# A change to a kernel

A Trainium2 kernel in raw Bass. Each change is traced through the code before it is run; then its result is given, and at the end why.

## The inputs

The reference program's inputs, by name, type and shape:

~~~text
x: float32 [2, 512, 128]
ctx_768: float32 [2, 32, 96]
L0_xattn_Wq: float32 [128, 128]
L0_xattn_bq: float32 [128]
L0_xattn_Wk: float32 [128, 96]
L0_xattn_bk: float32 [128]
L0_xattn_Wv: float32 [128, 96]
L0_xattn_bv: float32 [128]
L0_xattn_Wo: float32 [128, 128]
L0_xattn_bo: float32 [128]
L0_ffn_norm_scale: float32 [128]
L0_ffn_wg: float32 [128, 16]
L0_ffn_bg: float32 [16]
L0_ffn_w1: float32 [16, 128, 256]
L0_ffn_b1: float32 [16, 256]
L0_ffn_w2: float32 [16, 128, 128]
L0_ffn_b2: float32 [16, 128]
~~~

## The kernel

This version passes the check below. Parts that the changes do not touch are left out, as marked.

~~~python
import concourse.bass as bass
from concourse import mybir
from contextlib import ExitStack
FP32 = mybir.dt.float32
FP32R = mybir.dt.float32r
BF16 = mybir.dt.bfloat16
U32 = mybir.dt.uint32
ALU = mybir.AluOpType
ACT = mybir.ActivationFunctionType
AX = mybir.AxisListType
B = 2
T = 4
P = 128
N = T * P
D = 128
C = 96
KV = 32
H = 16
HD = D // H
G = 4
HG = H // G
VW = HD + 1
E = 16
I = 128
K = 4
LAG = 4
TOP = 8
SCALE = 1.0 / float(HD) ** 0.5
EPS = 1e-5
LIMIT = 7.0
ALPHA = 1.702
GELU_AT_LIMIT = LIMIT / (1.0 + 2.718281828459045 ** (-ALPHA * LIMIT))
PACK = {}
_at = 0
for _name, _n in (("wqT", D), ("woT", D), ("ident", P), ("wg", E), ("head_mask", H), ("group_mask", HG),
# ... lines 36 to 38 left out
PACK_COLS = _at
CTX = {"wkT": (0, D), "wvT": (D, 2 * D), "ctxT": (2 * D, 2 * D + B * KV)}
CTX_COLS = 2 * D + B * KV
W1 = 2 * I
Q = 4
QUADS = E // Q
def build(nc, x, pack, ctx, rows, b2, w1, w2, b1, out):
    gate_rows = nc.dram_tensor("gate_rows", (E, B, N), FP32).ap()
    st = ExitStack()
    with st:
        def sb(name, shape, dt=FP32):
            return st.enter_context(nc.sbuf_tensor(name, shape, dt))
        def sem(name):
            return st.enter_context(nc.semaphore(name))
# ... lines 53 to 59 left out
        b1p = sb("b1p", [I, E])
        def par(name):
            return pk[:, PACK[name][0]:PACK[name][1]]
        def cpar(name):
            return cx[:, CTX[name][0]:CTX[name][1]]
        ident = par("ident")
        half = sb("half", [P, T])
        ctx4 = sb("ctx4", [C + 1, B, G, KV])
        KT = sb("KT", [D, B, KV])
        KBD = sb("KBD", [D, B, H, KV])
        VBD = sb("VBD", [P, B, G, HG, VW])
        xb = sb("xb", [P, B, T, D])
# ... lines 72 to 75 left out
        xl = sb("xl", [P, B, T, D])
        xlT = sb("xlT", [D, B, N])
        qT = sb("qT", [D, B, N])
# ... lines 79 to 106 left out
        td = sb("td", [P, B, T, K])
        te = sb("te", [P, B, T, K])
# ... lines 109 to 113 left out
        gate = sb("gate", [P, B, T, E])
# ... lines 115 to 119 left out
        NS = 4
        ge = [sb(f"ge{s}", [I, N]) for s in range(NS)]
        bt = [sb(f"bt{s}", [I, N]) for s in range(NS)]
        pg = [sb(f"pg{s}", [I, N]) for s in range(NS)]
# ... lines 124 to 126 left out
        bank = [st.enter_context(nc.psum_tensor(f"bank{i}", [P, N], FP32)) for i in range(8)]
        XT, QW = bank[0], bank[1]
        SC = bank[2:6]
        PT = bank[6:8]
        XNT = [bank[2], bank[7]]
        LGP = [bank[3], bank[6]]
        GTP = [bank[6], bank[6]]
        BST = [bank[6], bank[7]]
        ACC = bank[0:2]
        HB = bank[2:4]
        HA = bank[4:6]
        pk_in = sem("pk_in")
        x_in = [sem(f"x_in{b}") for b in range(B)]
        ctx_in = sem("ctx_in")
# ... lines 141 to 143 left out
        w1_in = [sem(f"w1_in{q}") for q in range(QUADS)]
        w2_in = [sem(f"w2_in{s}") for s in range(Q)]
        gates_in = [[sem(f"gates_in{b}{s}") for s in range(Q)] for b in range(B)]
        half_set = sem("half_set"); warm_set = sem("warm_set")
        ctx4_made = sem("ctx4_made"); kv_psum = sem("kv_psum"); kt_made = sem("kt_made")
        kbd_made = sem("kbd_made"); vbd_made = sem("vbd_made"); xb_made = sem("xb_made")
        stats_made = sem("stats_made"); mv_made = sem("mv_made"); ve_made = sem("ve_made")
        rstd_made = sem("rstd_made"); xl_made = sem("xl_made"); xlT_psum = sem("xlT_psum")
        xlT_made = sem("xlT_made"); q_psum = sem("q_psum"); q_made = sem("q_made")
# ... lines 153 to 164 left out
        gate_made = sem("gate_made"); gT_psum = sem("gT_psum"); gT_made = sem("gT_made")
        gates_out = [sem(f"gates_out{b}") for b in range(B)]
        b1p_made = sem("b1p_made")
        first_w1h = sem("first_w1h"); first_w1l = sem("first_w1l")
        w1h_made = sem("w1h_made"); w1l_made = sem("w1l_made")
        hb_psum = sem("hb_psum"); ha_psum = sem("ha_psum")
        ge_made = sem("ge_made"); bt_made = sem("bt_made"); pg_made = sem("pg_made"); sg_made = sem("sg_made")
        down_done = sem("down_done"); o_made = sem("o_made")
        out_done = [sem(f"out_done{b}") for b in range(B)]
        def raw_w1(e):
            return w1_sb[:, bass.ds(e * W1, W1)]
        block = st.enter_context(nc.Block())
        @block.sync
        def _(sp):
            sp.dma_start(x_sb[:, 0], x[0].rearrange("(p t) c -> p t c", t=T)).then_inc(x_in[0], 16)
            sp.dma_start(x_sb[:, 1], x[1].rearrange("(p t) c -> p t c", t=T)).then_inc(x_in[1], 16)
            sp.dma_start(row_sb[:, 0:D], rows[0:D].partition_broadcast(P)).then_inc(rows_in, 16)
            sp.dma_start(row_sb[:, D:D + E], rows[D:D + E].partition_broadcast(P)).then_inc(rows_in, 16)
            for q in range(QUADS):
                sp.dma_start(w1_sb[:, q * Q * W1:(q + 1) * Q * W1],
                             w1[:, q * Q * W1:(q + 1) * Q * W1]).then_inc(w1_in[q], 16)
                if q == 0:
                    for s in range(Q):
                        sp.dma_start(w2s[s][:], w2[s]).then_inc(w2_in[s], 16)
                    sp.dma_start(b1_sb[:], b1).then_inc(b1_in, 16)
                    sp.dma_start(b2_sb[:], b2).then_inc(b2_in, 16)
            for b in range(B):
                sp.wait_ge(gT_made, b + 1)
                sp.dma_start(gate_rows[:, b], gT[:, b]).then_inc(gates_out[b], 16)
                sp.wait_ge(gates_out[b], 16)
                for s in range(Q):
                    sp.dma_start(gates_sb[b][s][:], gate_rows[s, b].partition_broadcast(P)
                                 ).then_inc(gates_in[b][s], 16)
            with sp.Fori(0, QUADS - 1) as q:
                for b in range(B):
                    for s in range(Q):
                        sp.wait_ge(pg_made, q * (B * Q) + (b * Q + s + 1))
                        sp.dma_start(gates_sb[b][s][:],
                                     gate_rows[bass.ds(q * Q + (Q + s), 1), b].partition_broadcast(P)
                                     ).then_inc(gates_in[b][s], 16)
                        if b == B - 1:
                            sp.wait_ge(down_done, q * (B * Q) + (b * Q + s + 1))
                            sp.dma_start(w2s[s][:], w2[bass.ds(q * Q + (Q + s), 1)].rearrange("a i d -> (a i) d")
                                         ).then_inc(w2_in[s], 16)
            for b in range(B):
                sp.wait_ge(o_made, b + 1)
                sp.dma_start(out[:, b], o_sb[:, b]).then_inc(out_done[b], 16)
            for b in range(B):
                sp.wait_ge(out_done[b], 16)
        @block.gpsimd
        def _(pool):
            nc.gpsimd.memset(half[:], -0.5).then_inc(half_set, 1)
            pool.wait_ge(half_set, 1)
            for b in range(B):
                pool.wait_ge(ve_made, b + 1)
                nc.gpsimd.tensor_tensor(rstd[:, b], ve[:, b], half[:], ALU.pow).then_inc(rstd_made, 1)
            pool.wait_ge(rows_in, 32)
            for b in range(B):
                pool.wait_ge(x_in[b], 16)
                nc.gpsimd.tensor_tensor(xb[:, b], x_sb[:, b],
                                        row_sb[:, 0:D].unsqueeze(1).to_broadcast([P, T, D]),
                                        ALU.add).then_inc(xb_made, 1)
            pool.wait_ge(pk_in, 16)
            nc.gpsimd.tensor_copy(wgh[:], par("wg")).then_inc(wgh_made, 1)
            pool.wait_ge(wgh_made, 1)
            nc.gpsimd.tensor_tensor(wgl[:], par("wg"), wgh[:].bitcast(FP32), ALU.subtract).then_inc(wgl_made, 1)
            pool.wait_ge(w1_in[0], 16)
            for s in range(Q):
                nc.gpsimd.tensor_copy(w1h[s][:], raw_w1(s)).then_inc(first_w1h, 1)
                pool.wait_ge(first_w1h, s + 1)
                nc.gpsimd.tensor_tensor(w1l[s][:], raw_w1(s), w1h[s][:].bitcast(FP32),
                                        ALU.subtract).then_inc(first_w1l, 1)
            pool.wait_ge(b1_in, 16)
            nc.gpsimd.tensor_scalar(b1p[:], b1_sb[:, E:2 * E], 1.0, None, ALU.add).then_inc(b1p_made, 1)
            for b in range(B):
                pool.wait_ge(v2b_made, b + 1)
                nc.gpsimd.tensor_tensor(r12[:, b], v2b[:, b], half[:], ALU.pow).then_inc(r12_made, 1)
                pool.wait_ge(v2a_made, b + 1)
                nc.gpsimd.tensor_tensor(r1[:, b], v2a[:, b], half[:], ALU.pow).then_inc(r1_made, 1)
                pool.wait_ge(r1_made, b + 1)
                nc.gpsimd.tensor_tensor(mr[:, b], mv2[:, b, :, 0], r1[:, b], ALU.mult).then_inc(mr_made, 1)
                nc.gpsimd.tensor_scalar(r1p[:, b], r1[:, b], 1.0, None, ALU.add).then_inc(nmr_made, 1)
                pool.wait_ge(mr_made, b + 1)
                nc.gpsimd.tensor_scalar(nmr[:, b], mr[:, b], -1.0, None, ALU.mult).then_inc(nmr_made, 1)
        @block.vector
        def _(dve):
            def moments(b):
                dve.wait_ge(x_in[b], 16)
                for t in range(T):
                    nc.vector.bn_stats(stats[:, b, t], x_sb[:, b, t]).then_inc(stats_made, 1)
                for t in range(T):
                    dve.wait_ge(stats_made, b * T + t + 1)
                    nc.vector.bn_aggr(mv[:, b, t], stats[:, b, t]).then_inc(mv_made, 1)
                dve.wait_ge(mv_made, T * (b + 1))
                nc.vector.tensor_scalar(ve[:, b], mv[:, b, :, 1], EPS, None, ALU.add).then_inc(ve_made, 1)
            def normalise(b):
                dve.wait_ge(rstd_made, b + 1)
                for t in range(T):
                    nc.vector.tensor_scalar(xl[:, b, t], x_sb[:, b, t], mv[:, b, t, 0:1], rstd[:, b, t:t + 1],
                                            ALU.subtract, ALU.mult).then_inc(xl_made, 1)
            def maximum(n):
                dve.wait_ge(scores_psum, n + 1)
                nc.vector.tensor_reduce(mx[:, n // T, n % T], SC[n % T][:].rearrange("p (h k) -> p h k", h=H),
                                        AX.X, ALU.max).then_inc(mx_made, 1)
            def less_maximum(n):
                dve.wait_ge(mx_made, n + 1)
                nc.vector.tensor_tensor(sd[:, n // T, n % T].rearrange("p (h k) -> p h k", h=H),
                                        SC[n % T][:].rearrange("p (h k) -> p h k", h=H),
                                        mx[:, n // T, n % T].unsqueeze(2).to_broadcast([P, H, KV]),
                                        ALU.subtract).then_inc(sd_made, 1)
            def one_over_sum(n):
                dve.wait_ge(pv_psum, n + 1)
                nc.vector.reciprocal(rs[:, n // T, n % T],
                                     PT[n % 2][:, 0:H * VW].rearrange("p (h d) -> p h d", h=H)[:, :, HD]
                                     ).then_inc(rs_made, 1)
            def divide(n):
                dve.wait_ge(rs_made, n + 1)
                nc.vector.tensor_tensor(on[:, n // T, n % T].rearrange("p (h d) -> p h d", h=H),
                                        PT[n % 2][:, 0:H * VW].rearrange("p (h d) -> p h d", h=H)[:, :, 0:HD],
                                        rs[:, n // T, n % T].unsqueeze(2).to_broadcast([P, H, HD]),
                                        ALU.mult).then_inc(on_made, 1)
            def residual(b):
                dve.wait_ge(wo_psum, b + 1)
                dve.wait_ge(xb_made, b + 1)
                nc.vector.tensor_tensor(x1[:, b], QW[:].rearrange("p (t c) -> p t c", t=T), xb[:, b],
                                        ALU.add).then_inc(x1_made, 1)
                dve.wait_ge(x1_made, b + 1)
                for t in range(T):
                    nc.vector.bn_stats(stats2[:, b, t], x1[:, b, t]).then_inc(stats2_made, 1)
                for t in range(T):
                    dve.wait_ge(stats2_made, b * T + t + 1)
                    nc.vector.bn_aggr(mv2[:, b, t], stats2[:, b, t]).then_inc(mv2_made, 1)
                dve.wait_ge(mv2_made, T * (b + 1))
                nc.vector.tensor_scalar(v2b[:, b], mv2[:, b, :, 1], 1.0 + EPS, EPS * EPS, ALU.mult,
                                        ALU.add).then_inc(v2b_made, 1)
                nc.vector.tensor_scalar(v2a[:, b], mv2[:, b, :, 1], EPS, None, ALU.add).then_inc(v2a_made, 1)
            def renormalise(b):
                dve.wait_ge(r12_made, b + 1)
                for t in range(T):
                    nc.vector.tensor_scalar(xn[:, b, t], x1[:, b, t], mv2[:, b, t, 0:1], r12[:, b, t:t + 1],
                                            ALU.subtract, ALU.mult).then_inc(xn_made, 1)
            def low_part(b):
                dve.wait_ge(xh_made, b + 1)
                nc.vector.scalar_tensor_tensor(xlo[:, b], XNT[b][:], par("norm_scale"), xh[:, b].bitcast(FP32),
                                               ALU.mult, ALU.subtract).then_inc(xlo_made, 1)
            def choose(b):
                dve.wait_ge(lg_psum, b + 1)
                nc.vector.tensor_tensor(lg[:, b], LGP[b][:, 0:T * E].rearrange("p (t e) -> p t e", t=T),
                                        row_sb[:, D:D + E].unsqueeze(1).to_broadcast([P, T, E]),
                                        ALU.add).then_inc(lg_made, 1)
                dve.wait_ge(lg_made, b + 1)
                for t in range(T):
                    nc.vector.max(top[:, b, t], lg[:, b, t]).then_inc(top_made, 1)
                dve.wait_ge(top_made, T * (b + 1))
                nc.vector.tensor_tensor(td[:, b], top[:, b, :, 0:K], top[:, b, :, 0:1].to_broadcast([P, T, K]),
                                        ALU.subtract).then_inc(td_made, 1)
                for t in range(T):
                    nc.vector.max_index(idx[:, b, t], top[:, b, t], lg[:, b, t]).then_inc(idx_made, 1)
                dve.wait_ge(idx_made, T * (b + 1))
                nc.vector.tensor_copy(idf[:, b], idx[:, b, :, 0:K]).then_inc(idf_made, 1)
            def weigh(b):
                dve.wait_ge(te_made, b + 1)
                nc.vector.tensor_reduce(ts[:, b], te[:, b], AX.X, ALU.add).then_inc(ts_made, 1)
                dve.wait_ge(idf_made, b + 1)
                nc.vector.tensor_tensor(oh[:, b], par("iota").unsqueeze(1).to_broadcast([P, T * K, E]),
                                        idf[:, b].rearrange("p t k -> p (t k)").unsqueeze(2)
                                        .to_broadcast([P, T * K, E]), ALU.is_equal).then_inc(oh_made, 1)
                dve.wait_ge(ts_made, b + 1)
                nc.vector.reciprocal(tr[:, b], ts[:, b]).then_inc(tr_made, 1)
                dve.wait_ge(tr_made, b + 1)
                nc.vector.tensor_tensor(gk[:, b], te[:, b], tr[:, b].unsqueeze(2).to_broadcast([P, T, K]),
                                        ALU.mult).then_inc(gk_made, 1)
                dve.wait_ge(gk_made, b + 1)
                dve.wait_ge(oh_made, b + 1)
                nc.vector.tensor_tensor(og[:, b], oh[:, b],
                                        gk[:, b].rearrange("p t k -> p (t k)").unsqueeze(2)
                                        .to_broadcast([P, T * K, E]), ALU.mult).then_inc(og_made, 1)
                dve.wait_ge(og_made, b + 1)
                nc.vector.tensor_reduce(gate[:, b], og[:, b].rearrange("p (t k) e -> p t e k", t=T),
                                        AX.X, ALU.add).then_inc(gate_made, 1)
            def upper(n, j, e):
                dve.wait_ge(hb_psum, n + 1)
                nc.vector.tensor_scalar(bt[j % NS][:], HB[j % 2][:], b1p[:, bass.ds(e, 1)], LIMIT + 1.0,
                                        ALU.add, ALU.min).then_inc(bt_made, 1)
            def gated(n, j, q):
                dve.wait_ge(bt_made, n + 1)
                dve.wait_ge(gates_in[j // Q][j % Q], q * 16 + 16)
                nc.vector.scalar_tensor_tensor(pg[j % NS][:], bt[j % NS][:], 1.0 - LIMIT, gates_sb[j // Q][j % Q][:],
                                               ALU.max, ALU.mult).then_inc(pg_made, 1)
            def product(n, j):
                dve.wait_ge(ge_made, n + 1)
                dve.wait_ge(pg_made, n + 1)
                nc.vector.scalar_tensor_tensor(sg[j % NS][:], ge[j % NS][:], GELU_AT_LIMIT, pg[j % NS][:],
                                               ALU.min, ALU.mult).then_inc(sg_made, 1)
            nc.vector.memset(warm[:], 0.0).then_inc(warm_set, 1)
            moments(0)
            dve.wait_ge(ctx_in, 16)
            nc.vector.tensor_copy(ctx4[:], cpar("ctxT").rearrange("c (b k) -> c b k", b=B).unsqueeze(2)
                                  .to_broadcast([C + 1, B, G, KV])).then_inc(ctx4_made, 1)
            normalise(0)
            moments(1)
            dve.wait_ge(kv_psum, 1)
            nc.vector.tensor_copy(KT[:], PT[0][:, 0:B * KV].rearrange("p (b k) -> p b k", b=B)).then_inc(kt_made, 1)
            dve.wait_ge(kt_made, 1)
            dve.wait_ge(pk_in, 16)
            for b in range(B):
                nc.vector.tensor_tensor(KBD[:, b], KT[:, b].unsqueeze(1).to_broadcast([D, H, KV]),
                                        par("head_mask").unsqueeze(2).to_broadcast([D, H, KV]),
                                        ALU.mult).then_inc(kbd_made, 1)
            normalise(1)
            dve.wait_ge(kv_psum, 2)
            for b in range(B):
                for g in range(G):
                    nc.vector.tensor_tensor(
                        VBD[:, b, g, :, 0:HD],
                        PT[1][:, b * D + g * 32:b * D + g * 32 + 32].rearrange("p (j d) -> p j d", d=HD),
                        par("group_mask").unsqueeze(2).to_broadcast([P, HG, HD]), ALU.mult).then_inc(vbd_made, 1)
                nc.vector.tensor_copy(VBD[:, b, :, :, HD], par("group_mask").unsqueeze(1)
                                      .to_broadcast([P, G, HG])).then_inc(vbd_made, 1)
            for n in range(B * T + LAG):
                if n >= LAG:
                    one_over_sum(n - LAG)
# ... lines 387 to 389 left out
                    divide(n - LAG)
                if n < B * T:
                    maximum(n)
                if n == T + LAG + 1:
                    residual(0)
            dve.wait_ge(rows_in, 32)
            renormalise(0)
            residual(1)
            low_part(0)
            choose(0)
            renormalise(1)
            weigh(0)
            dve.wait_ge(b1p_made, 1)
            low_part(1)
            upper(0, 0, 0)
            upper(1, 1, 1)
            choose(1)
            gated(0, 0, 0)
            gated(1, 1, 0)
            product(0, 0)
            weigh(1)
            for j in (2, 3):
                upper(j, j, j)
                product(j - 1, j - 1)
                gated(j, j, 0)
            def step(q, k):
                n, j = q * (B * Q) + (Q + k), (Q + k) % (B * Q)
                later = k // Q
                upper(n, j, q * Q + (Q * later + j % Q))
                product(n - 1, (j - 1) % (B * Q))
                gated(n, j, q + later)
# ... lines 421 to 436 left out
        def _(act):
            act.dma_start(cx[:], ctx).then_inc(ctx_in, 16)
            act.dma_start(pk[:], pack).then_inc(pk_in, 16)
            nc.scalar.preload_act_table(ACT.Exp)
            def query(b):
                act.wait_ge(xlT_psum, b + 1)
                nc.scalar.copy(xlT[:, b], XT[:]).then_inc(xlT_made, 1)
                act.wait_ge(q_psum, b + 1)
                nc.scalar.activation(qT[:, b], QW[:], ACT.Identity, bias=par("bq")).then_inc(q_made, 1)
            def exponential(n):
                act.wait_ge(sd_made, n + 1)
                nc.scalar.activation(pr[:, n // T, n % T], sd[:, n // T, n % T], ACT.Exp,
                                     scale=SCALE).then_inc(pr_made, 1)
            def out_of_psum(n):
                act.wait_ge(pT_psum, n + 1)
                nc.scalar.copy(pT[:, n // T, n % T], PT[n % 2][:]).then_inc(pT_made, 1)
            def output(b):
                act.wait_ge(oT_psum, b + 1)
                nc.scalar.copy(oT[:, b], XT[:]).then_inc(oT_made, 1)
            def bases(b):
                act.wait_ge(nmr_made, 2 * (b + 1))
                for t in range(T):
                    nc.scalar.activation(base[:, b, t], x1[:, b, t], ACT.Identity, bias=nmr[:, b, t:t + 1],
                                         scale=r1p[:, b, t:t + 1]).then_inc(base_made, 1)
            def high_part(b):
                act.wait_ge(xnT_psum, b + 1)
                nc.scalar.activation(xh[:, b], XNT[b][:], ACT.Copy, scale=par("norm_scale")).then_inc(xh_made, 1)
            def base_out(b):
                act.wait_ge(baseT_psum, B - b)
                nc.scalar.copy(baseT[:, b], BST[b][:]).then_inc(baseT_made, 1)
            def choice(b):
                act.wait_ge(td_made, b + 1)
                nc.scalar.activation(te[:, b], td[:, b], ACT.Exp).then_inc(te_made, 1)
            def gates(b):
                act.wait_ge(gT_psum, b + 1)
                nc.scalar.copy(gT[:, b], GTP[b][0:E, :]).then_inc(gT_made, 1)
            def activate(n, j, e):
                act.wait_ge(ha_psum, n + 1)
                nc.scalar.activation(ge[j % NS][:], HA[j % 2][:], ACT.Gelu_apprx_sigmoid,
                                     bias=b1_sb[:, bass.ds(e, 1)]).then_inc(ge_made, 1)
            act.wait_ge(pk_in, 16)
            query(0)
            query(1)
            for n in range(B * T + 1):
                if n < B * T:
                    exponential(n)
                if n:
                    out_of_psum(n - 1)
                if n == B * T - 1:
                    output(0)
            output(1)
            high_part(0)
            choice(0)
            bases(0)
            high_part(1)
            gates(0)
            act.wait_ge(b1_in, 16)
            activate(0, 0, 0)
            activate(1, 1, 1)
            choice(1)
            bases(1)
            activate(2, 2, 2)
            gates(1)
            activate(3, 3, 3)
            base_out(1)
            base_out(0)
            def step(q, k):
                n, j = q * (B * Q) + (Q + k), (Q + k) % (B * Q)
                activate(n, j, q * Q + (Q * (k // Q) + j % Q))
            for q in range(1, QUADS):
                act.wait_ge(w1_in[q], 16)
            with act.Fori(0, QUADS - 1) as q:
                for k in range(B * Q):
                    step(q, k)
                    if k < Q:
                        nc.scalar.copy(w1h[k][:], raw_w1(q * Q + (Q + k))).then_inc(w1h_made, 1)
            for k in range(Q):
                step(QUADS - 1, k)
        @block.tensor
        def _(pe):
            def warm_up(count):
                for _ in range(count):
                    nc.tensor.matmul(SC[0][:], warm[:, 0:P], warm[:], start=True, stop=True)
            def project(b):
                for t in range(T):
                    pe.wait_ge(xl_made, b * T + t + 1)
                    if b and t == 0:
                        pe.wait_ge(xlT_made, b)
                    last = nc.tensor.transpose(XT[:, t * P:(t + 1) * P], xl[:, b, t], ident)
                last.then_inc(xlT_psum, 1)
            def queries(b):
                pe.wait_ge(xlT_made, b + 1)
                if b:
                    pe.wait_ge(q_made, b)
                nc.tensor.matmul(QW[:], par("wqT"), xlT[:, b], start=True, stop=True).then_inc(q_psum, 1)
            def scores(n):
                b, t = n // T, n % T
                if t == 0:
                    pe.wait_ge(q_made, b + 1)
                    pe.wait_ge(kbd_made, b + 1)
                if b:
                    pe.wait_ge(sd_made, n - T + 1)
                nc.tensor.matmul(SC[t][:], qT[:, b, t * P:(t + 1) * P], KBD[:, b].rearrange("p h k -> p (h k)"),
                                 start=True, stop=True).then_inc(scores_psum, 1)
            def transpose_probs(n):
                pe.wait_ge(pr_made, n + 1)
                if n >= 2:
                    pe.wait_ge(on_made, n - 1)
                for g in range(G):
                    last = nc.tensor.transpose(PT[n % 2][:, g * P:(g + 1) * P],
                                               pr[:, n // T, n % T, g * P:(g + 1) * P], ident)
                last.then_inc(pT_psum, 1)
            def values(n):
                pe.wait_ge(pT_made, n + 1)
                for g in range(G):
                    last = nc.tensor.matmul(PT[n % 2][:, g * HG * VW:(g + 1) * HG * VW],
                                            pT[:, n // T, n % T, g * P:(g + 1) * P],
                                            VBD[:, n // T, g].rearrange("p j d -> p (j d)"), start=True, stop=True)
                last.then_inc(pv_psum, 1)
            def transpose_output(b):
                for t in range(T):
                    pe.wait_ge(on_made, b * T + t + 1)
                    last = nc.tensor.transpose(XT[:, t * P:(t + 1) * P], on[:, b, t], ident)
                last.then_inc(oT_psum, 1)
            def combine(b):
                pe.wait_ge(oT_made, b + 1)
                if b:
                    pe.wait_ge(x1_made, b)
                for t in range(T):
                    last = nc.tensor.matmul(QW[:, t * P:(t + 1) * P], oT[:, b, t * P:(t + 1) * P], par("woT"),
                                            start=True, stop=True)
                last.then_inc(wo_psum, 1)
            def transpose_xn(b):
                for t in range(T):
                    pe.wait_ge(xn_made, b * T + t + 1)
                    last = nc.tensor.transpose(XNT[b][:, t * P:(t + 1) * P], xn[:, b, t], ident)
                last.then_inc(xnT_psum, 1)
            def transpose_base(b):
                pe.wait_ge(base_made, T * (b + 1))
                if b == 0:
                    pe.wait_ge(gT_made, 2)
                for t in range(T):
                    last = nc.tensor.transpose(BST[b][:, t * P:(t + 1) * P], base[:, b, t], ident)
                last.then_inc(baseT_psum, 1)
            def logits(b):
                pe.wait_ge(xh_made, b + 1)
                pe.wait_ge(xlo_made, b + 1)
                pe.wait_ge(wgl_made, 1)
                if b:
                    pe.wait_ge(gT_made, 1)
                for t in range(T):
                    o, c = LGP[b][:, t * E:(t + 1) * E], slice(t * P, (t + 1) * P)
                    nc.tensor.matmul(o, xh[:, b, c], wgh[:], start=True, stop=False)
                    nc.tensor.matmul(o, xlo[:, b, c], wgh[:], start=False, stop=False)
                    last = nc.tensor.matmul(o, xh[:, b, c], wgl[:], start=False, stop=True)
                last.then_inc(lg_psum, 1)
            def transpose_gates(b):
                pe.wait_ge(gate_made, b + 1)
                if b:
                    pe.wait_ge(lg_made, 2)
                for t in range(T):
                    last = nc.tensor.transpose(GTP[b][0:E, t * P:(t + 1) * P], gate[:, b, t], ident)
                last.then_inc(gT_psum, 1)
            def bias_term(b):
                pe.wait_ge(gT_made, b + 1)
                pe.wait_ge(b2_in, 16)
                pe.wait_ge(x1_made, 2)
                nc.tensor.matmul(ACC[b][:], b2_sb[:], gT[:, b], start=True, stop=False, skip_group_check=True)
            def up(n, j):
                s, b = j % Q, j // Q
                if isinstance(n, int) and n < Q:
                    pe.wait_ge(first_w1l, n + 1)
                    pe.wait_ge(lg_made, 1)
                for cols, dst, done, read in ((slice(I, 2 * I), HB[j % 2], hb_psum, bt_made),
                                              (slice(0, I), HA[j % 2], ha_psum, ge_made)):
                    if not isinstance(n, int) or n >= 2:
                        pe.wait_ge(read, n - 1)
                    nc.tensor.matmul(dst[:], w1h[s][:, cols], xh[:, b], start=True, stop=False)
                    nc.tensor.matmul(dst[:], w1h[s][:, cols], xlo[:, b], start=False, stop=False)
                    nc.tensor.matmul(dst[:], w1l[s][:, cols], xh[:, b], start=False, stop=True).then_inc(done, 1)
            def down(n, j, q, last=False):
                s, b = j % Q, j // Q
                pe.wait_ge(sg_made, n + 1)
                if b == 0:
                    pe.wait_ge(w2_in[s], q * 16 + 16)
                nc.tensor.matmul(ACC[b][:], w2s[s][:], sg[j % NS][:], start=False, stop=last,
                                 skip_group_check=True).then_inc(down_done, 1)
            pe.wait_ge(warm_set, 1)
            warm_up(5)
            pe.wait_ge(ctx_in, 16)
            pe.wait_ge(ctx4_made, 1)
            nc.tensor.matmul(PT[0][:, 0:B * KV], cpar("wkT"), cpar("ctxT"), start=True, stop=True).then_inc(kv_psum, 1)
            for b in range(B):
                last = nc.tensor.matmul(PT[1][:, b * D:(b + 1) * D], ctx4[:, b].rearrange("c g k -> c (g k)"),
                                        cpar("wvT"), start=True, stop=True)
            last.then_inc(kv_psum, 1)
            pe.wait_ge(pk_in, 16)
            project(0)
            queries(0)
            project(1)
            pe.wait_ge(vbd_made, (G + 1) * B)
            for n in range(B * T + 3):
                if n == 2:
                    queries(1)
                if n < B * T:
                    scores(n)
                if n >= 3:
                    values(n - 3)
                if 2 <= n < B * T + 2:
                    transpose_probs(n - 2)
                if n == T + LAG:
                    transpose_output(0)
                if n == T + LAG + 1:
                    combine(0)
            transpose_output(1)
            transpose_xn(0)
            combine(1)
            logits(0)
            up(0, 0)
            transpose_xn(1)
            transpose_gates(0)
            up(1, 1)
            logits(1)
            bias_term(0)
            down(0, 0, 0)
            up(2, 2)
            transpose_gates(1)
            down(1, 1, 0)
            up(3, 3)
            transpose_base(1)
            bias_term(1)
            transpose_base(0)
            def step(q, k):
                n, j = q * (B * Q) + (Q + k), (Q + k) % (B * Q)
                if k >= Q:
                    pe.wait_ge(w1l_made, q * Q + (k - Q + 1))
                up(n, j)
                down(n - 2, (j - 2) % (B * Q), q + (1 if k - 2 >= Q else 0))
# ... lines 675 to 681 left out
def kernel(x, ctx_768, L0_xattn_Wq, L0_xattn_bq, L0_xattn_Wk, L0_xattn_bk, L0_xattn_Wv, L0_xattn_bv,
# ... lines 683 to 690 left out
    x, ctx, wq, bq, wk, bk, wv, bv, wo, bo, ns, wg, bg, w1, b1, w2, b2 = a
    f = np.float32
    p = np.arange(P)
    ident = np.eye(P, dtype=f)
    head_mask = (p[:, None] // HD == np.arange(H)[None]).astype(f)
    group_mask = (p[:, None] // KV == np.arange(HG)[None]).astype(f)
# ... lines 697 to 709 left out
    args = [nc.dram_tensor(f"in_{k}", v.shape, mybir.dt.from_np(v.dtype), kind="ExternalInput").ap()
            for k, v in arrays.items()]
    out = nc.dram_tensor("out", (D, B, N), FP32, kind="ExternalOutput").ap()
# ... lines 713 to 717 left out
~~~

## The check

Each version is built for the chip and then run in the instruction-level simulator with its race detector on. The run must end, and the outputs must be finite and agree with the reference within bounds. A version can fail by a data race, a semaphore race, a deadlock, NaN or inf, wrong values, a read of memory that it has not written, or a refusal by the build. The simulator fills memory that was never written with NaN and refuses most reads of bytes that still belong to an earlier tile.

## Change 1, to the kernel above

~~~diff
--- before.py
+++ after.py
@@ -23,13 +23,15 @@
 E = 16
 I = 128
 K = 4
+WARM = (9, 1)
 LAG = 4
 TOP = 8
 SCALE = 1.0 / float(HD) ** 0.5
 EPS = 1e-5
+EULER = 2.718281828459045
 LIMIT = 7.0
 ALPHA = 1.702
-GELU_AT_LIMIT = LIMIT / (1.0 + 2.718281828459045 ** (-ALPHA * LIMIT))
+GELU_AT_LIMIT = LIMIT / (1.0 + EULER ** (-ALPHA * LIMIT))
 PACK = {}
 _at = 0
 for _name, _n in (("wqT", D), ("woT", D), ("ident", P), ("wg", E), ("head_mask", H), ("group_mask", HG),
@@ -64,8 +66,8 @@
             return cx[:, CTX[name][0]:CTX[name][1]]
         ident = par("ident")
         half = sb("half", [P, T])
+        euler = sb("euler", [P, T, K])
         ctx4 = sb("ctx4", [C + 1, B, G, KV])
-        KT = sb("KT", [D, B, KV])
         KBD = sb("KBD", [D, B, H, KV])
         VBD = sb("VBD", [P, B, G, HG, VW])
         xb = sb("xb", [P, B, T, D])
@@ -129,10 +131,13 @@
         SC = bank[2:6]
         PT = bank[6:8]
         XNT = [bank[2], bank[7]]
-        LGP = [bank[3], bank[6]]
-        GTP = [bank[6], bank[6]]
+        LGP = [bank[3], bank[7]]
+        GTP = [bank[0], bank[1]]
         BST = [bank[6], bank[7]]
+        GB = [bank[6], bank[1]]
         ACC = bank[0:2]
+        QUERY_STEPS = ((0, slice(0, N // 2), bank[0], bank[1]), (0, slice(N // 2, N), bank[4], bank[5]),
+                       (1, slice(0, N), bank[0], bank[1]))
         HB = bank[2:4]
         HA = bank[4:6]
         pk_in = sem("pk_in")
@@ -144,8 +149,8 @@
         w1_in = [sem(f"w1_in{q}") for q in range(QUADS)]
         w2_in = [sem(f"w2_in{s}") for s in range(Q)]
         gates_in = [[sem(f"gates_in{b}{s}") for s in range(Q)] for b in range(B)]
-        half_set = sem("half_set"); warm_set = sem("warm_set")
-        ctx4_made = sem("ctx4_made"); kv_psum = sem("kv_psum"); kt_made = sem("kt_made")
+        half_set = sem("half_set"); euler_set = sem("euler_set"); te1_made = sem("te1_made"); warm_set = sem("warm_set")
+        ctx4_made = sem("ctx4_made"); kv_psum = sem("kv_psum");
         kbd_made = sem("kbd_made"); vbd_made = sem("vbd_made"); xb_made = sem("xb_made")
         stats_made = sem("stats_made"); mv_made = sem("mv_made"); ve_made = sem("ve_made")
         rstd_made = sem("rstd_made"); xl_made = sem("xl_made"); xlT_psum = sem("xlT_psum")
@@ -165,6 +170,7 @@
         gate_made = sem("gate_made"); gT_psum = sem("gT_psum"); gT_made = sem("gT_made")
         gates_out = [sem(f"gates_out{b}") for b in range(B)]
         b1p_made = sem("b1p_made")
+        gb_psum = sem("gb_psum")
         first_w1h = sem("first_w1h"); first_w1l = sem("first_w1l")
         w1h_made = sem("w1h_made"); w1l_made = sem("w1l_made")
         hb_psum = sem("hb_psum"); ha_psum = sem("ha_psum")
@@ -192,7 +198,7 @@
                 sp.wait_ge(gT_made, b + 1)
                 sp.dma_start(gate_rows[:, b], gT[:, b]).then_inc(gates_out[b], 16)
                 sp.wait_ge(gates_out[b], 16)
-                for s in range(Q):
+                for s in range(0 if b else 2, Q):
                     sp.dma_start(gates_sb[b][s][:], gate_rows[s, b].partition_broadcast(P)
                                  ).then_inc(gates_in[b][s], 16)
             with sp.Fori(0, QUADS - 1) as q:
@@ -214,6 +220,10 @@
         @block.gpsimd
         def _(pool):
             nc.gpsimd.memset(half[:], -0.5).then_inc(half_set, 1)
+            nc.gpsimd.memset(euler[:], EULER).then_inc(euler_set, 1)
+            pool.wait_ge(ctx_in, 16)
+            nc.gpsimd.tensor_copy(ctx4[:], cpar("ctxT").rearrange("c (b k) -> c b k", b=B).unsqueeze(2)
+                                  .to_broadcast([C + 1, B, G, KV])).then_inc(ctx4_made, 1)
             pool.wait_ge(half_set, 1)
             for b in range(B):
                 pool.wait_ge(ve_made, b + 1)
@@ -246,6 +256,9 @@
                 nc.gpsimd.tensor_scalar(r1p[:, b], r1[:, b], 1.0, None, ALU.add).then_inc(nmr_made, 1)
                 pool.wait_ge(mr_made, b + 1)
                 nc.gpsimd.tensor_scalar(nmr[:, b], mr[:, b], -1.0, None, ALU.mult).then_inc(nmr_made, 1)
+            pool.wait_ge(euler_set, 1)
+            pool.wait_ge(td_made, 2)
+            nc.gpsimd.tensor_tensor(te[:, 1], euler[:], td[:, 1], ALU.pow).then_inc(te1_made, 1)
         @block.vector
         def _(dve):
             def moments(b):
@@ -262,6 +275,22 @@
                 for t in range(T):
                     nc.vector.tensor_scalar(xl[:, b, t], x_sb[:, b, t], mv[:, b, t, 0:1], rstd[:, b, t:t + 1],
                                             ALU.subtract, ALU.mult).then_inc(xl_made, 1)
+            def keys(b):
+                dve.wait_ge(kv_psum, 1)
+                dve.wait_ge(pk_in, 16)
+                nc.vector.tensor_tensor(KBD[:, b], PT[0][:, b * KV:(b + 1) * KV].unsqueeze(1)
+                                        .to_broadcast([D, H, KV]),
+                                        par("head_mask").unsqueeze(2).to_broadcast([D, H, KV]),
+                                        ALU.mult).then_inc(kbd_made, 1)
+            def value_blocks():
+                dve.wait_ge(kv_psum, 2)
+                nc.vector.tensor_tensor(VBD[:, :, :, :, 0:HD].rearrange("p b g j d -> p (b g) j d"),
+                                        PT[1][:, 0:B * D].rearrange("p (a j d) -> p a j d", j=HG, d=HD),
+                                        par("group_mask").unsqueeze(1).unsqueeze(3)
+                                        .to_broadcast([P, B * G, HG, HD]), ALU.mult).then_inc(vbd_made, 1)
+                nc.vector.tensor_copy(VBD[:, :, :, :, HD].rearrange("p b g j -> p (b g) j"),
+                                      par("group_mask").unsqueeze(1).to_broadcast([P, B * G, HG])
+                                      ).then_inc(vbd_made, 1)
             def maximum(n):
                 dve.wait_ge(scores_psum, n + 1)
                 nc.vector.tensor_reduce(mx[:, n // T, n % T], SC[n % T][:].rearrange("p (h k) -> p h k", h=H),
@@ -323,7 +352,7 @@
                 dve.wait_ge(idx_made, T * (b + 1))
                 nc.vector.tensor_copy(idf[:, b], idx[:, b, :, 0:K]).then_inc(idf_made, 1)
             def weigh(b):
-                dve.wait_ge(te_made, b + 1)
+                dve.wait_ge((te_made, te1_made)[b], 1)
                 nc.vector.tensor_reduce(ts[:, b], te[:, b], AX.X, ALU.add).then_inc(ts_made, 1)
                 dve.wait_ge(idf_made, b + 1)
                 nc.vector.tensor_tensor(oh[:, b], par("iota").unsqueeze(1).to_broadcast([P, T * K, E]),
@@ -348,8 +377,13 @@
                                         ALU.add, ALU.min).then_inc(bt_made, 1)
             def gated(n, j, q):
                 dve.wait_ge(bt_made, n + 1)
-                dve.wait_ge(gates_in[j // Q][j % Q], q * 16 + 16)
+                dve.wait_ge(gates_in[j // Q][j % Q], q * 16 + (0 if j < 2 else 16))
                 nc.vector.scalar_tensor_tensor(pg[j % NS][:], bt[j % NS][:], 1.0 - LIMIT, gates_sb[j // Q][j % Q][:],
+                                               ALU.max, ALU.mult).then_inc(pg_made, 1)
+            def first_gated(n):
+                dve.wait_ge(bt_made, n + 1)
+                dve.wait_ge(gb_psum, n + 1)
+                nc.vector.scalar_tensor_tensor(pg[n][:], bt[n][:], 1.0 - LIMIT, GB[n][:],
                                                ALU.max, ALU.mult).then_inc(pg_made, 1)
             def product(n, j):
                 dve.wait_ge(ge_made, n + 1)
@@ -358,29 +392,9 @@
                                                ALU.min, ALU.mult).then_inc(sg_made, 1)
             nc.vector.memset(warm[:], 0.0).then_inc(warm_set, 1)
             moments(0)
-            dve.wait_ge(ctx_in, 16)
-            nc.vector.tensor_copy(ctx4[:], cpar("ctxT").rearrange("c (b k) -> c b k", b=B).unsqueeze(2)
-                                  .to_broadcast([C + 1, B, G, KV])).then_inc(ctx4_made, 1)
             normalise(0)
+            keys(0)
             moments(1)
-            dve.wait_ge(kv_psum, 1)
-            nc.vector.tensor_copy(KT[:], PT[0][:, 0:B * KV].rearrange("p (b k) -> p b k", b=B)).then_inc(kt_made, 1)
-            dve.wait_ge(kt_made, 1)
-            dve.wait_ge(pk_in, 16)
-            for b in range(B):
-                nc.vector.tensor_tensor(KBD[:, b], KT[:, b].unsqueeze(1).to_broadcast([D, H, KV]),
-                                        par("head_mask").unsqueeze(2).to_broadcast([D, H, KV]),
-                                        ALU.mult).then_inc(kbd_made, 1)
-            normalise(1)
-            dve.wait_ge(kv_psum, 2)
-            for b in range(B):
-                for g in range(G):
-                    nc.vector.tensor_tensor(
-                        VBD[:, b, g, :, 0:HD],
-                        PT[1][:, b * D + g * 32:b * D + g * 32 + 32].rearrange("p (j d) -> p j d", d=HD),
-                        par("group_mask").unsqueeze(2).to_broadcast([P, HG, HD]), ALU.mult).then_inc(vbd_made, 1)
-                nc.vector.tensor_copy(VBD[:, b, :, :, HD], par("group_mask").unsqueeze(1)
-                                      .to_broadcast([P, G, HG])).then_inc(vbd_made, 1)
             for n in range(B * T + LAG):
                 if n >= LAG:
                     one_over_sum(n - LAG)
@@ -390,28 +404,37 @@
                     divide(n - LAG)
                 if n < B * T:
                     maximum(n)
+                if n == 0:
+                    keys(1)
+                if n == 1:
+                    normalise(1)
+                if n == 2:
+                    value_blocks()
                 if n == T + LAG + 1:
                     residual(0)
+                if n == T + LAG + 2:
+                    renormalise(0)
+            low_part(0)
+            residual(1)
             dve.wait_ge(rows_in, 32)
-            renormalise(0)
-            residual(1)
-            low_part(0)
             choose(0)
             renormalise(1)
             weigh(0)
             dve.wait_ge(b1p_made, 1)
+            upper(0, 0, 0)
             low_part(1)
-            upper(0, 0, 0)
             upper(1, 1, 1)
+            first_gated(0)
+            first_gated(1)
+            product(0, 0)
             choose(1)
-            gated(0, 0, 0)
-            gated(1, 1, 0)
-            product(0, 0)
+            upper(2, 2, 2)
+            product(1, 1)
             weigh(1)
-            for j in (2, 3):
-                upper(j, j, j)
-                product(j - 1, j - 1)
-                gated(j, j, 0)
+            upper(3, 3, 3)
+            gated(2, 2, 0)
+            product(2, 2)
+            gated(3, 3, 0)
             def step(q, k):
                 n, j = q * (B * Q) + (Q + k), (Q + k) % (B * Q)
                 later = k // Q
@@ -438,11 +461,14 @@
             act.dma_start(cx[:], ctx).then_inc(ctx_in, 16)
             act.dma_start(pk[:], pack).then_inc(pk_in, 16)
             nc.scalar.preload_act_table(ACT.Exp)
-            def query(b):
-                act.wait_ge(xlT_psum, b + 1)
-                nc.scalar.copy(xlT[:, b], XT[:]).then_inc(xlT_made, 1)
-                act.wait_ge(q_psum, b + 1)
-                nc.scalar.activation(qT[:, b], QW[:], ACT.Identity, bias=par("bq")).then_inc(q_made, 1)
+            def project_out(i):
+                b, cols, xt, _ = QUERY_STEPS[i]
+                act.wait_ge(xlT_psum, i + 1)
+                nc.scalar.copy(xlT[:, b, cols], xt[:, cols]).then_inc(xlT_made, 1)
+            def query(i):
+                b, cols, _, qw = QUERY_STEPS[i]
+                act.wait_ge(q_psum, i + 1)
+                nc.scalar.activation(qT[:, b, cols], qw[:, cols], ACT.Identity, bias=par("bq")).then_inc(q_made, 1)
             def exponential(n):
                 act.wait_ge(sd_made, n + 1)
                 nc.scalar.activation(pr[:, n // T, n % T], sd[:, n // T, n % T], ACT.Exp,
@@ -475,6 +501,8 @@
                 nc.scalar.activation(ge[j % NS][:], HA[j % 2][:], ACT.Gelu_apprx_sigmoid,
                                      bias=b1_sb[:, bass.ds(e, 1)]).then_inc(ge_made, 1)
             act.wait_ge(pk_in, 16)
+            project_out(0)
+            project_out(1)
             query(0)
             query(1)
             for n in range(B * T + 1):
@@ -482,21 +510,25 @@
                     exponential(n)
                 if n:
                     out_of_psum(n - 1)
-                if n == B * T - 1:
+                if n == 1:
+                    project_out(2)
+                if n == 2:
+                    query(2)
+                if n == B * T - 2:
                     output(0)
             output(1)
             high_part(0)
             choice(0)
-            bases(0)
+            nc.scalar.preload_act_table(ACT.Gelu_apprx_sigmoid)
             high_part(1)
-            gates(0)
             act.wait_ge(b1_in, 16)
             activate(0, 0, 0)
             activate(1, 1, 1)
-            choice(1)
-            bases(1)
+            gates(0)
+            bases(0)
             activate(2, 2, 2)
             gates(1)
+            bases(1)
             activate(3, 3, 3)
             base_out(1)
             base_out(0)
@@ -517,23 +549,26 @@
             def warm_up(count):
                 for _ in range(count):
                     nc.tensor.matmul(SC[0][:], warm[:, 0:P], warm[:], start=True, stop=True)
-            def project(b):
-                for t in range(T):
+            def project(i):
+                b, cols, xt, _ = QUERY_STEPS[i]
+                if b:
+                    pe.wait_ge(xlT_made, 1)
+                for t in range(cols.start // P, cols.stop // P):
                     pe.wait_ge(xl_made, b * T + t + 1)
-                    if b and t == 0:
-                        pe.wait_ge(xlT_made, b)
-                    last = nc.tensor.transpose(XT[:, t * P:(t + 1) * P], xl[:, b, t], ident)
+                    last = nc.tensor.transpose(xt[:, t * P:(t + 1) * P], xl[:, b, t], ident)
                 last.then_inc(xlT_psum, 1)
-            def queries(b):
-                pe.wait_ge(xlT_made, b + 1)
+            def queries(i):
+                b, cols, _, qw = QUERY_STEPS[i]
+                pe.wait_ge(xlT_made, i + 1)
                 if b:
-                    pe.wait_ge(q_made, b)
-                nc.tensor.matmul(QW[:], par("wqT"), xlT[:, b], start=True, stop=True).then_inc(q_psum, 1)
+                    pe.wait_ge(q_made, 1)
+                nc.tensor.matmul(qw[:, cols], par("wqT"), xlT[:, b, cols], start=True, stop=True).then_inc(q_psum, 1)
             def scores(n):
                 b, t = n // T, n % T
                 if t == 0:
-                    pe.wait_ge(q_made, b + 1)
                     pe.wait_ge(kbd_made, b + 1)
+                if n in (0, T // 2, T):
+                    pe.wait_ge(q_made, 1 + n // (T // 2))
                 if b:
                     pe.wait_ge(sd_made, n - T + 1)
                 nc.tensor.matmul(SC[t][:], qT[:, b, t * P:(t + 1) * P], KBD[:, b].rearrange("p h k -> p (h k)"),
@@ -542,12 +577,18 @@
                 pe.wait_ge(pr_made, n + 1)
                 if n >= 2:
                     pe.wait_ge(on_made, n - 1)
+                elif n == 0:
+                    pe.wait_ge(kbd_made, B)
+                else:
+                    pe.wait_ge(vbd_made, 2)
                 for g in range(G):
                     last = nc.tensor.transpose(PT[n % 2][:, g * P:(g + 1) * P],
                                                pr[:, n // T, n % T, g * P:(g + 1) * P], ident)
                 last.then_inc(pT_psum, 1)
             def values(n):
                 pe.wait_ge(pT_made, n + 1)
+                if n == 0:
+                    pe.wait_ge(vbd_made, 2)
                 for g in range(G):
                     last = nc.tensor.matmul(PT[n % 2][:, g * HG * VW:(g + 1) * HG * VW],
                                             pT[:, n // T, n % T, g * P:(g + 1) * P],
@@ -573,8 +614,10 @@
                 last.then_inc(xnT_psum, 1)
             def transpose_base(b):
                 pe.wait_ge(base_made, T * (b + 1))
-                if b == 0:
-                    pe.wait_ge(gT_made, 2)
+                if b:
+                    pe.wait_ge(lg_made, 2)
+                else:
+                    pe.wait_ge(pg_made, 1)
                 for t in range(T):
                     last = nc.tensor.transpose(BST[b][:, t * P:(t + 1) * P], base[:, b, t], ident)
                 last.then_inc(baseT_psum, 1)
@@ -582,8 +625,6 @@
                 pe.wait_ge(xh_made, b + 1)
                 pe.wait_ge(xlo_made, b + 1)
                 pe.wait_ge(wgl_made, 1)
-                if b:
-                    pe.wait_ge(gT_made, 1)
                 for t in range(T):
                     o, c = LGP[b][:, t * E:(t + 1) * E], slice(t * P, (t + 1) * P)
                     nc.tensor.matmul(o, xh[:, b, c], wgh[:], start=True, stop=False)
@@ -593,10 +634,19 @@
             def transpose_gates(b):
                 pe.wait_ge(gate_made, b + 1)
                 if b:
-                    pe.wait_ge(lg_made, 2)
+                    pe.wait_ge(pg_made, 2)
                 for t in range(T):
                     last = nc.tensor.transpose(GTP[b][0:E, t * P:(t + 1) * P], gate[:, b, t], ident)
                 last.then_inc(gT_psum, 1)
+            def spread_gates(n):
+                pe.wait_ge(gate_made, 1)
+                if n == 1:
+                    pe.wait_ge(x1_made, 2)
+                for t in range(T):
+                    last = nc.tensor.matmul(GB[n][:, t * P:(t + 1) * P],
+                                            gate[:, 0, t, n:n + 1].to_broadcast([P, P]), ident,
+                                            start=True, stop=True)
+                last.then_inc(gb_psum, 1)
             def bias_term(b):
                 pe.wait_ge(gT_made, b + 1)
                 pe.wait_ge(b2_in, 16)
@@ -606,6 +656,7 @@
                 s, b = j % Q, j // Q
                 if isinstance(n, int) and n < Q:
                     pe.wait_ge(first_w1l, n + 1)
+                if isinstance(n, int) and n == 1:
                     pe.wait_ge(lg_made, 1)
                 for cols, dst, done, read in ((slice(I, 2 * I), HB[j % 2], hb_psum, bt_made),
                                               (slice(0, I), HA[j % 2], ha_psum, ge_made)):
@@ -622,47 +673,52 @@
                 nc.tensor.matmul(ACC[b][:], w2s[s][:], sg[j % NS][:], start=False, stop=last,
                                  skip_group_check=True).then_inc(down_done, 1)
             pe.wait_ge(warm_set, 1)
-            warm_up(5)
+            warm_up(WARM[0])
             pe.wait_ge(ctx_in, 16)
+            nc.tensor.matmul(PT[0][:, 0:B * KV], cpar("wkT"), cpar("ctxT"), start=True, stop=True).then_inc(kv_psum, 1)
             pe.wait_ge(ctx4_made, 1)
-            nc.tensor.matmul(PT[0][:, 0:B * KV], cpar("wkT"), cpar("ctxT"), start=True, stop=True).then_inc(kv_psum, 1)
             for b in range(B):
                 last = nc.tensor.matmul(PT[1][:, b * D:(b + 1) * D], ctx4[:, b].rearrange("c g k -> c (g k)"),
                                         cpar("wvT"), start=True, stop=True)
             last.then_inc(kv_psum, 1)
             pe.wait_ge(pk_in, 16)
+            warm_up(WARM[1])
             project(0)
+            project(1)
             queries(0)
-            project(1)
-            pe.wait_ge(vbd_made, (G + 1) * B)
+            queries(1)
             for n in range(B * T + 3):
                 if n == 2:
-                    queries(1)
+                    project(2)
+                if n == 3:
+                    queries(2)
                 if n < B * T:
                     scores(n)
                 if n >= 3:
                     values(n - 3)
                 if 2 <= n < B * T + 2:
                     transpose_probs(n - 2)
-                if n == T + LAG:
+                if n == B * T - 1:
                     transpose_output(0)
-                if n == T + LAG + 1:
+                if n == B * T:
                     combine(0)
+            transpose_xn(0)
             transpose_output(1)
-            transpose_xn(0)
+            logits(0)
             combine(1)
-            logits(0)
             up(0, 0)
+            up(1, 1)
             transpose_xn(1)
+            spread_gates(0)
             transpose_gates(0)
-            up(1, 1)
+            spread_gates(1)
+            up(2, 2)
             logits(1)
             bias_term(0)
             down(0, 0, 0)
-            up(2, 2)
+            up(3, 3)
             transpose_gates(1)
             down(1, 1, 0)
-            up(3, 3)
             transpose_base(1)
             bias_term(1)
             transpose_base(0)
~~~

### Trace

1. The hunks, in order.
- Constants: `WARM`, `EULER`; `GELU_AT_LIMIT` keeps its value.
- SBUF: `euler` [128,4,4] added, `KT` removed.
- Banks: `LGP[1]` moves from 6 to 7, `GTP` to banks 0 and 1, new `GB` = 6 and 1, and `QUERY_STEPS` over banks 0/1, 4/5, 0/1.
- Semaphores: `euler_set`, `te1_made`, `gb_psum` added; `kt_made` gone.
- SP: the first gate loads for b=0 skip s=0,1.
- Pool: `euler`, `ctx4`, and `te[:,1]` by pow.
- DVE: `keys`, `value_blocks`, `first_gated`; waits in `weigh` and `gated`; tail reordered.
- ACT: `project_out`/`query` split in three; Gelu preload; `choice(1)` dropped; tail reordered.
- PE: three query steps, moved waits, `spread_gates`, tail reordered.

2. Context. Pool waits `ctx_in` 16, writes `ctx4`, and PE waits `ctx4_made` 1 before its PT[1] matmuls. The wkT matmul now comes before that wait but reads only `cx`, behind `ctx_in`. DVE `keys(0)` reads bank 6 after `kv_psum` 1, while PE can be writing bank 7: different banks. `keys(1)` reads bank 6 later. Can `transpose_probs(0)` overwrite bank 6 first? It has `pe.wait_ge(kbd_made, B)`, so no.

3. `value_blocks` reads bank 7 as a = b*G+g, j, d, column b*128+g*32+j*8+d, the old indices. The output merges b and g: stride of b is 4*36, of g is 36, so one dim of 8. Each operand has three free dims, and only one is in PSUM, which the Trainium skill's PSUM page allows on VectorE. VBD columns 0:8 and 8 are both filled. Two increments are made; `transpose_probs(1)` (the next bank 7 writer) and `values(0)` wait `vbd_made` 2. The old (G+1)*B = 10 is no longer waited for in a printed line.

4. Query steps. `project(0)` writes bank 0 columns 0:256, `project(1)` bank 4 columns 256:512; `queries(0)` bank 1, `queries(1)` bank 5. ACT order is out 0, out 1, query 0, query 1, against `xlT_psum` 1,2 and `q_psum` 1,2. Do scores into banks 4 and 5 hit a pending ACT read? `scores(2)` waits `q_made` 1+2//2 = 2, which covers both reads, and `scores(3)` follows it. `scores(4)` waits 3. `project(2)` waits `xlT_made` 1 (bank 0 read), and `queries(2)` waits `xlT_made` 3 and `q_made` 1 (bank 1 read).

5. Cycle test in the attention loop. At PE n=2, `project(2)` needs `xl_made` 8, from `normalise(1)` in DVE trip 1, which follows `maximum(1)`; that needs only `scores(1)`. PE then issues `scores(2)` and `transpose_probs(0)`. At n=3, `queries(2)` needs ACT `project_out(2)`, behind `exponential(1)` and `out_of_psum(0)`. Lines 387 to 389, which hold the `less_maximum` call, are left out and unchanged; `exponential(1)` needs `sd_made` 2. With scores 0..2 already issued, DVE trip 2 is free to run, and `value_blocks` ends it. `values(0)` then has its data.
A later trip: `transpose_output(0)` at n=7 needs `on_made` 4, `divide(3)` in DVE trip 7, fed by `values(3)` at PE n=6. ACT `output(0)` follows `out_of_psum(5)`, whose transposes precede it at PE n=7. `combine(0)` at n=8 feeds `residual(0)` in DVE trip 9. `transpose_probs(7)` needs `on_made` 6, made before `residual(0)` in that trip. No cycle.

6. Start of the tail. `transpose_xn(0)` needs `xn_made` 4 (DVE trip 10, fed by Pool `r12`, fed by `residual(0)`) and writes bank 2; SC[0] readers ended, since PE waited for `pr_made` 8. `transpose_output(1)` needs `on_made` 8; bank 0 was released by `oT_made` 1. ACT `output(1)`, `high_part(0)`; DVE `low_part(0)`; PE `logits(0)` into bank 3; `combine(1)`; `residual(1)`. `up(0,0)` writes bank 2: its XNT readers ended with `xh_made` 1 and `xlo_made` 1, both waited in `logits(0)`. Is dropping `lg_made` for n=0 harmful? `up(0)` touches banks 2 and 4 only; bank 3 belongs to `up(1)`, which keeps the wait.

7. `spread_gates`. Output [m,c] = sum over p of gate[p,0,t,n]*ident[p,c] = gate[c,0,t,n], the same row on every partition, matching the old broadcast row with columns t*P+c. Both operands are fp32 SBUF; a column step of 0 repeats the source. Bank 6: the last PT[0] reader is `divide(6)`, covered by `on_made` 8. Bank 1 for n=1: `residual(1)` reads QW, covered by `x1_made` 2. `transpose_gates(0)` writes bank 0: `oT_made` 2 was waited in `combine(1)`. `first_gated` has one PSUM input, GB, and SBUF `bt`, after `gb_psum` n+1.

8. Remaining bank handoffs.
- `transpose_xn(1)` in bank 7: PT[1] ended with `on_made` 8.
- `logits(1)` in bank 7: XNT[1] readers ended with `xh_made` 2 and `xlo_made` 2.
- `transpose_base(1)` in bank 7: `lg_made` 2.
- `transpose_base(0)` in bank 6: `pg_made` 1 ends GB[0].
- `transpose_gates(1)` in bank 1: `pg_made` 2 ends GB[1].
- `bias_term(0)`/`(1)` in banks 0/1: `gT_made` 1/2 end the ACT reads.
A `first_mm` clears its whole bank's bits on the quadrants it writes, as the PSUM page states. Here every earlier group in banks 0 and 1 is complete before `bias_term` starts accumulation, and nothing else starts a group there afterwards in the printed lines.

9. Cycle test in the tail. PE blocks at `spread_gates(0)` on `gate_made` 1; DVE reaches it through `choose(0)`, `renormalise(1)`, `weigh(0)`. Those need ACT `choice(0)`, which precedes `high_part(1)`, and Pool `r12` for b=1. `up(2)` needs `bt_made` 1 and `ge_made` 1; ACT `activate(0)` comes after `high_part(1)`, whose transposes are already issued. `choose(1)` needs `logits(1)`, after `up(2)`, while `product(0)` needs only `ge_made` 1. `upper(2)` has `hb_psum` 3. `up(3)` precedes `transpose_gates(1)`, so `upper(3)` cannot be starved. `product(1)` needs `activate(1)`, ahead of `gates(0)`; `product(2)` needs `activate(2)`, behind `bases(0)`, whose `nmr_made` 2 Pool has made. `gated(2)` needs the SP load after `gT_made` 1.

10. Pool `te[:,1]`: euler**td, td ≤ 0, so finite and equal to exp(td). It waits `euler_set` 1 and `td_made` 2; `weigh(1)` waits `te1_made` 1. `nmr` for b=1 needs only `residual(1)`, so Pool arrives. With `choice(1)` gone, ACT needs no Exp after the Gelu preload.

11. Gate counts. For j=0,1 only the SP loop loads: 16 per trip. First use in `step` is k=4, later=1: wait (0+1)*16+0 = 16. Last, q=2: 48, against three loads = 48. For j=2: 64 against 16+48. SP's first load waits `pg_made` 1, from `first_gated(0)`. Tail j=4..7 keeps 16 more. Each reload follows the preceding consumer through `pg_made`, so no two loads share a wait.

12. Slots of four: `activate(4)` overwrites ge[0] after `ha_psum` 5; PE passed `sg_made` 2 in `down(1)` first, so `product(0)` has read. bt and pg reuse stays on DVE, behind its `pg_made` waits in `product` and its `hb_psum` waits in `upper`. Lines 421 to 436 and 675 to 681 are left out; the printed counts fit the loops as defined.

13. Forecast: the riskiest new access is GB[1] in bank 1 between `residual(1)`, `first_gated(1)` and `transpose_gates(1)`; `pe.wait_ge(x1_made, 2)` and `pe.wait_ge(pg_made, 2)` close it. No fault was found. Residual risk lies in the builder's view of the zero-step stationary operand. A pass is expected.

Verdict before the run: it passes the check (chance of passing: 85 in 100).

### Result

The version passed the check.

## Why change 1 passed

A near version read memory that it had not written, or went out of bounds:

~~~text
RuntimeError: Attempt to read data for sbuf tensor gate (id: 63) accessed memory that's uninitialized
~~~

From that version to this one:

~~~diff
--- before.py
+++ after.py
@@ -69,5 +69,4 @@
         euler = sb("euler", [P, T, K])
         ctx4 = sb("ctx4", [C + 1, B, G, KV])
-        KT = sb("KT", [D, B, KV])
         KBD = sb("KBD", [D, B, H, KV])
         VBD = sb("VBD", [P, B, G, HG, VW])
@@ -152,5 +151,5 @@
         gates_in = [[sem(f"gates_in{b}{s}") for s in range(Q)] for b in range(B)]
         half_set = sem("half_set"); euler_set = sem("euler_set"); te1_made = sem("te1_made"); warm_set = sem("warm_set")
-        ctx4_made = sem("ctx4_made"); kv_psum = sem("kv_psum"); kt_made = sem("kt_made")
+        ctx4_made = sem("ctx4_made"); kv_psum = sem("kv_psum");
         kbd_made = sem("kbd_made"); vbd_made = sem("vbd_made"); xb_made = sem("xb_made")
         stats_made = sem("stats_made"); mv_made = sem("mv_made"); ve_made = sem("ve_made")
@@ -641,4 +640,5 @@
                 last.then_inc(gT_psum, 1)
             def spread_gates(n):
+                pe.wait_ge(gate_made, 1)
                 if n == 1:
                     pe.wait_ge(x1_made, 2)
~~~

The easiest place to break is the new read of `gate` on PE. `spread_gates` uses `gate[:, 0, t, n:n + 1].to_broadcast([P, P])` as a matmul operand, and DVE writes that buffer in the last instruction of `weigh(0)`, which ends in `.then_inc(gate_made, 1)`. The line that orders the two is `pe.wait_ge(gate_made, 1)`, the first line of `spread_gates`.

No earlier PE wait does it. The call before it, `transpose_xn(1)`, waits for `xn_made` up to 8. Those increments come from `renormalise(1)`, which DVE issues before `weigh(0)`. PE can therefore reach `spread_gates(0)` with `gate[:, 0]` unwritten. `transpose_gates(0)` has its own `gate_made` wait, but it is issued afterwards.

The near version lacked this line, and its message names the buffer: "sbuf tensor gate (id: 63) accessed memory that's uninitialized". The message does not name the reading instruction, but without the line `spread_gates(0)` is the only reader of `gate` in the printed code that no `gate_made` wait precedes: `spread_gates(1)` comes after the wait in `transpose_gates(0)`. The other lines that differ only drop `KT` and `kt_made`, which no printed line of the new version uses.

The value 1 is enough: both spreads read only b=0, and `weigh(0)` makes the first increment. The rule comes from the message together with the code: a read must wait for its writer. The Trainium skill's overview page also says engines run in parallel and synchronise only through semaphores.

The trace in hindsight. Step 9 comes nearest to the deciding line: it has PE block "at `spread_gates(0)` on `gate_made` 1", but only to test for a cycle. Step 7, which should own the read of `gate`, checks indices and banks and omits its writer. Step 13 names GB[1] as the riskiest access instead.

Step 9 is false in "`product(0)` needs only `ge_made` 1": the code also has `dve.wait_ge(pg_made, n + 1)`, so `pg_made` 1 is needed, from `first_gated(0)`, which waits for `gb_psum` 1. No cycle follows, since both spreads are issued before `up(2)`.

The pass settles step 13's doubt about the zero-step stationary operand for the build and simulator; no chip run is shown. Steps 5 and 12 rest partly on left-out lines.

To carry over. When a change gives an engine an earlier reader of a buffer, as `spread_gates` reads `gate` ahead of `transpose_gates`, check that the engine has passed a wait that covers the writer before the new reader's first read.
